# A change to a kernel

A Trainium2 kernel in raw Bass. Each change is traced through the code before it is run; then its result is given, and at the end why.

## The inputs

From the reference program:

~~~python
kernel_name = 'mk_pixart_seq_d4_seqx_r4_d05e4d'
~~~

The reference program's inputs, by name, type and shape:

~~~text
x: float32 [2, 1024, 256]
ctx_1024: float32 [2, 64, 256]
cond_1024: float32 [2, 256]
L0_xcond_Wq: float32 [256, 256]
L0_xcond_bq: float32 [256]
L0_xcond_Wkv: float32 [256, 512]
L0_xcond_bkv: float32 [512]
L0_xcond_Wp: float32 [256, 256]
L0_xcond_bp: float32 [256]
L0_xcond_Wss_q: float32 [256, 512]
L0_xcond_bss_q: float32 [512]
L0_xcond_Wss_kv: float32 [256, 512]
L0_xcond_bss_kv: float32 [512]
L1_xcond_ln_gamma: float32 [256]
L1_xcond_ln_beta: float32 [256]
L1_xcond_Wq: float32 [256, 256]
L1_xcond_Wk: float32 [256, 256]
L1_xcond_Wv: float32 [256, 256]
L1_xcond_router_W: float32 [768, 3]
L1_xcond_router_b: float32 [3]
L1_xcond_e_w1: float32 [3, 768, 512]
L1_xcond_e_b1: float32 [3, 512]
L1_xcond_e_w2: float32 [3, 512, 256]
L1_xcond_e_b2: float32 [3, 256]
L1_xcond_gate_w1: float32 [768, 256]
L1_xcond_gate_b1: float32 [256]
L1_xcond_gate_w2: float32 [256, 256]
L1_xcond_gate_b2: float32 [256]
L1_xcond_out_w: float32 [256, 256]
L1_xcond_out_b: float32 [256]
L2_xcond_W_mod: float32 [256, 1536]
L2_xcond_b_mod: float32 [1536]
L2_xcond_W_qkv: float32 [256, 768]
L2_xcond_b_qkv: float32 [768]
L2_xcond_W_proj: float32 [256, 256]
L2_xcond_b_proj: float32 [256]
L2_xcond_W_qc: float32 [256, 256]
L2_xcond_b_qc: float32 [256]
L2_xcond_W_kvc: float32 [256, 512]
L2_xcond_b_kvc: float32 [512]
L2_xcond_W_cproj: float32 [256, 256]
L2_xcond_b_cproj: float32 [256]
L2_xcond_W_mlp1: float32 [256, 1024]
L2_xcond_b_mlp1: float32 [1024]
L2_xcond_W_mlp2: float32 [1024, 256]
L2_xcond_b_mlp2: float32 [256]
L3_xcond_w_ada: float32 [256, 2304]
L3_xcond_b_ada: float32 [2304]
L3_xcond_w_qkv: float32 [256, 768]
L3_xcond_b_qkv: float32 [768]
L3_xcond_w_so: float32 [256, 256]
L3_xcond_b_so: float32 [256]
L3_xcond_w_q: float32 [256, 256]
L3_xcond_b_q: float32 [256]
L3_xcond_w_kv: float32 [256, 512]
L3_xcond_b_kv: float32 [512]
L3_xcond_w_co: float32 [256, 256]
L3_xcond_b_co: float32 [256]
L3_xcond_w_m1: float32 [256, 2048]
L3_xcond_b_m1: float32 [2048]
L3_xcond_w_m2: float32 [1024, 256]
L3_xcond_b_m2: float32 [256]
~~~

## The kernel

This version passes the check below. Parts that the changes do not touch are left out, as marked.

~~~python
from contextlib import ExitStack
import numpy as np
import concourse.bass as bass
import concourse.mybir as mybir
F32 = mybir.dt.float32
F32R = mybir.dt.float32r
ALU = mybir.AluOpType
ACT = mybir.ActivationFunctionType
X = mybir.AxisListType.X
P = 128
D = 256
KC = D // P
B = 2
L = 1024
T = L // P
NB = 2
TB = T // NB
BLK = TB * P
H = 16
HD = D // H
HC = P // HD
S = 64
SHIFT = 64
E = 3
RH = 512
MC = E * RH // P
HID = 1024
NC_HID = HID // P
TOPK = 16
VS = HD + 1
QK_SCALE = float(HD) ** -0.5
# ... lines 32 to 36 left out
M3_SH_SA, M3_SC_SA, M3_G_SA, M3_SH_CA, M3_SC_CA, M3_G_CA, M3_SH_ML, M3_SC_ML, M3_G_ML = range(20, 38, 2)
N_MOD = 38
M_BG = 38
# ... lines 40 to 42 left out
N_MC = 62
C_BQ0, C_BP0, C_BK0, C_GAMMA, C_BETA, C_GB2, C_OUTB = range(62, 76, 2)
C_BQ2, C_BK2, C_BQC, C_BKC, C_BCP, C_BM1 = 76, 78, 80, 82, 84, 86
C_BQ3, C_BK3, C_BQ3C, C_BK3C, C_BM13 = 94, 96, 98, 100, 102
C_COND, C_B2 = 118, 122
N_COL = 128
N_LN, N_Q, N_RES = 8, 3, 8
N_HT = 2 * N_LN + 2
NP = H // 2
N_RING = 2 + H * T + NP
# ... lines 53 to 59 left out
N_UNIT = T * KC
N_CU = NB * KC
# ... lines 62 to 70 left out
def build(nc, out, g):
    es = ExitStack()
    with es:
        base = (nc.sbuf_base + 63) // 64 * 64
        top = [base]
        def at(name, shape, dt, offset):
            return nc.alloc_sbuf_tensor_at(name, shape, dt, offset=offset)
        def keep(name, shape, dt=F32):
            size = int(np.prod(shape[1:])) * 4
            o = top[0]
            top[0] = o + (size + 31) // 32 * 32
            return at(name, shape, dt, o)
# ... lines 83 to 86 left out
        def sem(name):
            return es.enter_context(nc.semaphore(name))
        ident = keep("ident", [P, P])
        head_mask = keep("head_mask", [P, HC])
        ones_ctx = keep("ones_ctx", [P, 32])
        ones_win = keep("ones_win", [P, 2, 32])
        ones_pair = keep("ones_pair", [P, 2 * HD])
# ... lines 94 to 99 stand in the diff
        vb3 = keep("vb3", [P, D])
        rb = keep("rb", [P, E])
        colT = keep("colT", [P, N_COL])
        mod2 = keep("mod2", [P, B, N_MC])
        kT2 = keep("kT2", [P, 3, KC, B, S])
# ... lines 105 to 109 left out
        mod = keep("mod", [P, N_MC])
# ... lines 111 to 118 left out
        hT = keep("hT", [P, NB, KC, BLK])
# ... lines 120 to 124 left out
        mx = keep("mx", [P, 2, H])
# ... lines 126 to 133 left out
        RA = region(40 * 1024 + 64)
        RC1 = region(34 * 1024)
        RC2 = region(24 * 1024)
        RF = region(48 * 1024)
        assert top[0] <= nc.sbuf_usable_end, (top[0], nc.sbuf_usable_end)
        K1 = 1024
# ... lines 140 to 150 left out
        (wproj, wqc, wcp, wm1, wm2, wqkv3, wso, wq3, wco), e1 = weights(RC1, [
            ("wproj", [P, KC, D]), ("wqc", [P, KC, D]), ("wcp", [P, KC, D]), ("wm1", [P, KC, HID]),
            ("wm2", [P, NC_HID, D]), ("wqkv3", [P, KC, 3 * D]), ("wso", [P, KC, D]), ("wq3", [P, KC, D]),
            ("wco", [P, KC, D])])
        assert e1 <= RC2
        (w3a, w3b), e2 = weights(RC2, [("w3a", [P, KC, 2 * HID]), ("w3b", [P, NC_HID, D])])
# ... lines 157 to 173 left out
        qT = at("qT", [P, NB, KC, BLK], F32, RF + 8 * K1)
        oT = at("oT", [P, NB, KC, BLK], F32, RF + 8 * K1)
# ... lines 176 to 180 left out
        ctxT = at("ctxT", [P, 2, 4, BLK], F32, RF + 24 * K1)
        maxT = at("maxT", [P, NB, BLK], F32, RF + 42 * K1)
        m8 = at("m8", [P, 2, H, TOPK], F32, RF + 22 * K1)
        prob = at("prob", [P, 2, 1024], F32, RF + 24 * K1)
        probT = at("probT", [P, 2, HC, P], F32, RF + 32 * K1)
# ... lines 186 to 192 stand in the diff
        gT = at("gT", [P, NB, KC, BLK], F32, RC2 + 12 * K1)
        g1 = [at("g1_0", [P, KC, BLK], F32, RC2 + 20 * K1), at("g1_1", [P, KC, BLK], F32, RF + 24 * K1)]
        p1 = at("p1", [P, NB, TB, 2, S], F32, RF + 24 * K1)
        pT = at("pT", [E, NB, BLK], F32, RF + 28 * K1)
        p_bc = at("p_bc", [P, NB, E, BLK], F32, RF + 32 * K1)
# ... lines 198 to 220 left out
        w3b_hi = [at("w3b_hi0", [P, NC_HID // 2, D], F32R, RC1), at("w3b_hi1", [P, NC_HID // 2, D], F32R, RC1 + 22 * K1)]
        w3b_lo = at("w3b_lo", [P, NC_HID, D], F32R, RC2 + 16 * K1)
        hs3 = [at("hs3_0", [P, KC, BLK], F32R, RF + 44 * K1), at("hs3_1", [P, KC, BLK], F32R, RF + 32 * K1)]
        prod_lo = [at("prod_lo0", [P, 4, BLK], F32R, RA), at("prod_lo1", [P, 4, BLK], F32R, RF + 16 * K1)]
        prod_hi = [at("prod_hi0", [P, 4, BLK], F32R, RA + 8 * K1), at("prod_hi1", [P, 4, BLK], F32R, RF + 24 * K1)]
# ... lines 226 to 232 stand in the diff
        ra_ld, rc2_ld, out_stored = sem("ra_ld"), sem("rc2_ld"), [sem("out_stored0"), sem("out_stored1")]
        x_ld = [sem("x_ld0"), sem("x_ld1")]
        set_pe, set_act, set_dve, set_pool = sem("set_pe"), sem("set_act"), sem("set_dve"), sem("set_pool")
        mrow_done, mrow_copied = sem("mrow_done"), sem("mrow_copied")
        dve_step, ctx_var, ctx_rstd = sem("dve_step"), sem("ctx_var"), sem("ctx_rstd")
        begun = sem("begun")
        ve_ready, rstd_ready, xhat_ready = sem("ve_ready"), sem("rstd_ready"), sem("xhat_ready")
        ln_turned, hT_ready = sem("ln_turned"), sem("hT_ready")
        q_done, qT_ready = sem("q_done"), sem("qT_ready")
        kblk_ready, kpair_ready, cm_ready, cm_read, cm_turned, maxT_ready, cs_ready, cs_exp, csum_done, cpv_done, co_ready = (sem(n) for n in (
            "kblk_ready", "kpair_ready", "cm_ready", "cm_read", "cm_turned", "maxT_ready", "cs_ready", "cs_exp", "csum_done", "cpv_done", "co_ready"))
        ts_ready, ts_read, top_marked, top_sub, top_exp, top_ready, tp_turned, tpT_ready, tpv_done, to_ready, to_turned, toT_ready = (sem(n) for n in (
            "ts_ready", "ts_read", "top_marked", "top_sub", "top_exp", "top_ready", "tp_turned", "tpT_ready", "tpv_done", "to_ready", "to_turned", "toT_ready"))
        y_done, yT_ready, y_turned, x_final = sem("y_done"), sem("yT_ready"), sem("y_turned"), sem("x_final")
# ... lines 247 to 254 left out
        ot_turned, passed = sem("ot_turned"), sem("passed")
        fill_ld, spread_ld, mrow_ld = sem("fill_ld"), [sem(f"spread_ld{i}") for i in range(4)], [sem("mrow_ld0"), sem("mrow_ld1")]
        h1_done, h1_act, h1_ready, w2_done = (sem(n) for n in (
            "h1_done", "h1_act", "h1_ready", "w2_done"))
        h2_done, h2_ready, w22_done = sem("h2_done"), sem("h2_ready"), sem("w22_done")
        h3_done, h3_read, w32_done = sem("h3_done"), sem("h3_read"), sem("w32_done")
        w3_hi, w3_split, hs3_hi, hs3_lo, h3_hi = sem("w3_hi"), sem("w3_split"), sem("hs3_hi"), [sem("hs3_lo0"), sem("hs3_lo1")], sem("h3_hi")
        prod_pool, prod_dve, lo_pool, lo_dve = sem("prod_pool"), sem("prod_dve"), sem("lo_pool"), sem("lo_dve")
        v_done, v_ready, v2_clear = sem("v_done"), sem("v_ready"), sem("v2_clear")
        ring_ready, ring_read, hi_ready, lo_ready, full_done, full_ready = (sem(n) for n in (
            "ring_ready", "ring_read", "hi_ready", "lo_ready", "full_done", "full_ready"))
        st_ready, st_read, pv2_done, acc_read, mt_ready = (sem(n) for n in (
            "st_ready", "st_read", "pv2_done", "acc_read", "mt_ready"))
# ... lines 268 to 275 stand in the diff
        vectors = ("L0_xcond_bss_q", "L0_xcond_bss_kv", "L2_xcond_b_mod", "L3_xcond_b_ada", "L2_xcond_b_proj",
                   "L2_xcond_b_mlp2", "L3_xcond_b_so", "L3_xcond_b_co", "L3_xcond_b_m2", "L1_xcond_e_b1",
                   "L1_xcond_gate_b1", "L0_xcond_bq", "L0_xcond_bp", "L0_xcond_bkv", "L1_xcond_ln_gamma",
# ... lines 279 to 372 left out
        def _(pe):
            def linear(bank, w, m, src, each=None):
                for c in range(KC):
                    if each is not None:
                        pe.wait_ge(each[0], each[1] + c + 1)
                    ins = pe.matmul(ps[:, bank, :], w[:, c, m * P:(m + 1) * P], src[:, c, :],
                                    start=c == 0, stop=c == KC - 1)
                return ins
# ... lines 381 to 464 left out
            pe.wait_ge(set_dve, 7)
            with pe.Fori(0, B) as b:
                def keep_busy(bank, times):
                    for _ in range(times):
                        pe.matmul(ps[:, bank, :], filler[:, 0:P], filler[:, :], start=True, stop=True)
                def ln(i, k, bank=None):
                    bank = 4 * k if bank is None else bank
                    for t in range(TB):
                        pe.wait_ge(xhat_ready, b * 2 * N_LN * TB + (2 * i + k) * TB + t + 1)
# ... lines 474 to 482 stand in the diff
                        if o_wait is not None:
                            pe.wait_ge(*o_wait)
                        linear(bank, w, 0, src[:, k], each).then_inc(y_done, 1)
                        linear(bank + 1, w, 1, src[:, k]).then_inc(y_done, 1)
                    else:
                        bank = 4 * k if bank is None else bank
                        for c in range(KC):
                            if not whole or c == 0:
                                pe.wait_ge(yT_ready, b * 4 * N_RES + 2 * (2 * i + k) + (KC if whole else c + 1))
                            for t in range(TB):
                                ins = pe.transpose(ps[:, bank + t // 2, t % 2 * D + c * P:t % 2 * D + (c + 1) * P],
                                                   yT[:, k, c, t * P:(t + 1) * P], ident[:, :])
                                if c == KC - 1 and t % 2:
                                    ins.then_inc(y_turned, 1)
                def context_attention(i, norm, col, wq, step, w):
                    t0, h0, u0 = b * T + T // 2 * i, b * 2 * NB + NB * i, b * 2 * N_CU + N_CU * i
                    def token_scores(j):
                        if j % 2:
                            pe.wait_ge(cm_read, t0 + j)
                        for t in range(2 * j, 2 * j + 2):
                            for c in range(KC):
                                for r in range(4):
                                    rows, o = slice(32 * r, 32 * r + 32), t % 2 * D + c * P
# ... lines 506 to 513 left out
                    def key_scores(u):
# ... lines 515 to 519 left out
                        for r in range(4):
                            rows = slice(32 * r, 32 * r + 32)
# ... lines 522 to 524 left out
                        for r in range(4):
                            rows = slice(32 * r, 32 * r + 32)
# ... lines 527 to 864 left out
                for k in range(NB):
                    for m in range(NC_HID + 2):
# ... lines 867 to 876 left out
                        if k == 0 and m == 5:
                            ln(4, 1, bank=6)
                        if k == 1 and m == 4:
# ... lines 880 to 925 stand in the diff
                        for odd in range(2):
# ... lines 927 to 951 stand in the diff
                        pe.wait_ge(qT_ready, b * 2 * N_Q + 4 + t // TB + 1)
                    if t == 0:
                        pe.wait_ge(kblk_ready, b + 1)
                    else:
                        pe.wait_ge(ts_read, t0 + t)
                    for c in range(KC):
                        ins = pe.matmul(ps[:, c, :], qT[:, t // TB, c, t % TB * P:(t % TB + 1) * P],
                                        kblk[:, c, :, :].rearrange("p h s -> p (h s)"), start=True, stop=True)
# ... lines 960 to 968 stand in the diff
                            pe.wait_ge(to_ready, t0 + t)
                        for j in range(4):
                            ins = pe.transpose(ps[:, 2 + half, j * P:(j + 1) * P], prob3[:, t % 3, (4 * half + j) * P:(4 * half + j + 1) * P], ident[:, :])
# ... lines 972 to 1006 left out
                def down(n):
# ... lines 1008 to 1012 left out
                    hi = w3b_hi[m // 4][:, m % 4]
                    for j in range(KC):
                        cols = slice(j * P, (j + 1) * P)
                        for i, (w, part) in enumerate(((hi[:, cols], prod_hi), (w3b_lo[:, m, cols], prod_hi), (hi[:, cols], prod_lo))):
# ... lines 1017 to 1036 stand in the diff
                residual(6, 0, False, wco, (toT_ready, t0 + TB), bank=6)
                top_scores(6)
                residual(6, 0, True, bank=4)
# ... lines 1040 to 1084 left out
        def _(act):
            def affine(dst, src, scale, bias):
                return act.activation(dst, src, ACT.Identity, bias=bias, scale=scale)
# ... lines 1088 to 1097 left out
            for bb in range(B):
                for c in range(KC):
                    col = C_COND + bb * KC + c
# ... lines 1101 to 1122 left out
            with act.Fori(0, B) as b:
                act.wait_ge(begun, b + 1)
                def ln(i, k, cols, bank=None):
                    bank = 4 * k if bank is None else bank
                    act.wait_ge(ln_turned, b * 2 * N_LN + 2 * i + k + 1)
                    def evict(dst, c):
                        if cols is None:
                            return act.activation(dst, ps[:, bank + c, :], ACT.Copy)
                        table, scale, bias = cols
                        return affine(dst, ps[:, bank + c, :], table[:, scale + c:scale + c + 1], table[:, bias + c:bias + c + 1])
                    def high(c):
                        return hs1[:, k, c, :] if i == 1 else hs[:, k, 0, c, :] if i == 4 else hs3[k][:, c, :]
                    if i in (4, 7):
                        for c in range(KC):
                            evict(high(c), c).then_inc(hs2_hi if i == 4 else hs3_hi, 1)
                    for c in range(KC):
                        evict(hT[:, k, c, :], c).then_inc(hT_ready, 1)
                    if i == 1:
# ... lines 1141 to 1150 stand in the diff
                        if done is not None:
                            act.wait_ge(y_done, b * 24 + 2 * done + c + 1)
                        affine(yT[:, k, c, :], ps[:, bank + c, :], 1.0 if scale is None else mod[:, scale + c:scale + c + 1],
                               bias[:, c:c + 1]).then_inc(yT_ready, 1)
                def context_attention(i, norm, norm_cols, col, done, scale, bias, next_ln, cols):
                    h0, u0 = b * 2 * NB + NB * i, b * 2 * N_CU + N_CU * i
                    def maxima(k):
                        act.wait_ge(cm_turned, h0 + k + 1)
                        act.activation(maxT[:, k, :], ps[:, 6 * k, :], ACT.Copy).then_inc(maxT_ready, 1)
                    def exp(u):
                        act.wait_ge(cs_ready, u0 + u + 1)
                        if u >= 2:
                            act.wait_ge(cpv_done, u0 + u - 1)
                        for r in range(0, 4, 2):
                            act.activation(ctxT[:, u % 2, r:r + 2, :], ps[:, r:r + 2, :], ACT.Exp, scale=QK_SCALE).then_inc(cs_exp, 1)
# ... lines 1166 to 1228 left out
                u0 = b * N_RING
                keys, turned = [0], {}
# ... lines 1231 to 1259 left out
                for qk in range(2):
                    col = (C_BQ2, C_BK2)[qk] + 1
# ... lines 1262 to 1295 left out
                for n in range(NB * NC_HID):
# ... lines 1297 to 1307 left out
                    if n == NC_HID + 7:
                        ln(5, 0, (mod, M3_SC_SA, M3_SH_SA), 4)
                mlp_out(w22_done, 1, M_G_M, mod[:, M_BG + 2:M_BG + 2 + KC])
                def window_queries_keys(k):
                    for m in range(KC):
                        act.wait_ge(qk3_done, b * NB * 4 + 4 * k + m + 1)
# ... lines 1314 to 1343 stand in the diff
                    if t >= 3:
                        act.wait_ge(tp_turned, 2 * t0 + 2 * t - 4)
                    act.activation(prob3[:, t % 3, :], ps[:, 0:2, :].rearrange("p a n -> p (a n)"), ACT.Copy).then_inc(ts_read, 1)
                def exp(t):
                    act.wait_ge(top_sub, t0 + t + 1)
                    act.activation(prob3[:, t % 3, :], prob3[:, t % 3, :], ACT.Exp, scale=QK_SCALE).then_inc(top_exp, 1)
                def turned(t):
                    for half in range(2):
                        act.wait_ge(tp_turned, 2 * t0 + 2 * t + half + 1)
                        if t >= 2:
                            act.wait_ge(tpv_done, t0 + t - 1)
                        act.activation(probT[:, t % 2, 4 * half:4 * half + 4, :], ps[:, 2 + half, :].rearrange("p (j q) -> p j q", q=P), ACT.Copy).then_inc(tpT_ready, 1)
# ... lines 1356 to 1360 left out
                def hidden(n):
# ... lines 1362 to 1367 left out
                    col = C_BM13 + NC_HID + m
                    affine(up3[k][:, m % 4, :], ps[:, 5, :], 1.0, colT[:, col:col + 1]).then_inc(h3_read, 1)
                def product_hi(n):
# ... lines 1371 to 1374 left out
                        act.wait_ge(prod_dve, b * N_DVE3 + n + 1 - N_POOL3)
                    act.activation(prod_hi[k][:, m % 4, :], gate3[k][:, m % 4, :], ACT.Copy).then_inc(h3_hi, 1)
# ... lines 1377 to 1391 stand in the diff
                    top_copy(t + 2)
                    turned(t)
                outputs3(3)
                exp(4)
# ... lines 1396 to 1437 left out
        def _(dve):
            steps = [0]
            def link(ins):
                steps[0] += 1
                ins.then_inc(dve_step, 1)
                dve.wait_ge(dve_step, steps[0])
# ... lines 1444 to 1449 left out
            for v in range(2):
                dve.tensor_scalar(s_xh[:, v, :], s_ctx[:, :], s_st[:, 6:7], s_st[:, 10 + v:11 + v], ALU.subtract, ALU.mult)
            dve.tensor_copy(s_xh[:, 2, :], s_ctx[:, :]).then_inc(set_dve, 1)
# ... lines 1453 to 1458 stand in the diff
            link(dve.memset(v_ctx2[:, :, :, :, :], 0.0))
            dve.wait_ge(set_dve, 2)
            dve.wait_ge(set_pe, 3)
            def plus_biases(first, bank, lot, lots, chunks):
                n = lots * chunks
                rows = ps[:, bank, :].rearrange("p (q i s) -> p s i q", q=4, i=4)
# ... lines 1465 to 1514 left out
            with dve.Fori(0, B) as b:
                dve.sem_clear(dve_step)
                steps[0] = 0
                def statistics(i, k):
                    for t in range(TB):
                        ins = dve.bn_stats(st[:, k, t, :], x[:, TB * k + t, :])
                    link(ins)
                    for t in range(TB):
                        ins = dve.bn_aggr(mv[:, k, t, :], st[:, k, t, :])
                    link(ins)
                    dve.tensor_scalar(ve[:, k, :], mv[:, k, :, 1], EPS5 if i < 2 else EPS6, None, ALU.add).then_inc(ve_ready, 1)
                def normalise(i, k):
                    dve.wait_ge(rstd_ready, b * 2 * N_LN + 2 * i + k + 1)
                    for t in range(TB):
                        dve.tensor_scalar(xhat[:, TB * k + t, :], x[:, TB * k + t, :], mv[:, k, t, 0:1], rstd[:, k, t:t + 1], ALU.subtract, ALU.mult).then_inc(xhat_ready, 1)
                def residual(i, k, bank=None):
                    bank = 4 * k if bank is None else bank
                    for j in range(TB // 2):
                        dve.wait_ge(y_turned, b * 4 * N_RES + 2 * (2 * i + k) + j + 1)
                        two = x[:, TB * k + 2 * j:TB * k + 2 * j + 2, :].rearrange("p t d -> p (t d)")
                        ins = dve.tensor_tensor(two, two, ps[:, bank + j, :], ALU.add)
                    return ins
# ... lines 1537 to 1543 left out
                def build_keys(i):
                    for c in range(KC):
                        dve.tensor_tensor(kblk[:, c, :, :], kT[:, i, c, :].unsqueeze(1).broadcast_to([P, HC, S]),
                                                head_mask[:, :].unsqueeze(2).broadcast_to([P, HC, S]), ALU.mult)
                    dve.tensor_copy(vx[:, :, 0:2 * HD], v_ctx[:, i, :, :])
                    dve.tensor_copy(vx[:, :, 2 * HD:], ones_ctx[:, :].unsqueeze(1).broadcast_to([P, HC, 64 - 2 * HD])).then_inc(kblk_ready, 1)
# ... lines 1550 to 1563 left out
                def context_attention(i, step):
                    t0, u0 = b * T + T // 2 * i, b * 2 * N_CU + N_CU * i
# ... lines 1566 to 1726 left out
                u0 = b * N_RING
# ... lines 1728 to 1733 left out
                def low_parts(qk):
                    dve.wait_ge(hi_ready, b * 2 * KC + qk + 1)
                    col = (C_BQ2, C_BK2)[qk]
# ... lines 1737 to 1794 left out
                def add_v3(k):
                    dve.wait_ge(v3_done, b * NB + k + 1)
                    for j in range(2):
                        t = TB * k + 2 * j
                        for odd in range(2):
# ... lines 1800 to 1839 stand in the diff
                def taken_by_head(t):
                    return taken[:, t % 2, :].rearrange("p (h s) -> p h s", s=S)
                def best(t):
                    dve.wait_ge(ts_read, t0 + t + 1)
                    dve.sem_inc(passed, 1)
# ... lines 1845 to 1870 left out
                def times(n):
                    k, m = n // NC_HID, n % NC_HID
                    dve.wait_ge(h3_read, n0 + n + 1)
                    dve.tensor_tensor(gate3[k][:, m % 4, :], gate3[k][:, m % 4, :], up3[k][:, m % 4, :], ALU.mult).then_inc(prod_dve, 1)
                def product_lo(n):
                    k, m = n // NC_HID, n % NC_HID
                    dve.wait_ge(h3_hi, n0 + n + 1)
                    dve.tensor_tensor(prod_lo[k][:, m % 4, :], gate3[k][:, m % 4, :], prod_hi[k][:, m % 4, :].bitcast(F32), ALU.subtract).then_inc(lo_dve, 1)
                def add(k, bank):
                    link(residual(6, k, bank))
                    statistics(7, k)
                for t in range(T):
                    best(t)
# ... lines 1884 to 1894 stand in the diff
                    mask(t)
                divide(7)
# ... lines 1897 to 1915 left out
        def _(pool):
# ... lines 1917 to 1922 left out
            with pool.Fori(0, B) as b:
                def ln(i, blocks=range(NB)):
                    for k in blocks:
                        pool.wait_ge(ve_ready, b * 2 * N_LN + 2 * i + k + 1)
                        pool.tensor_tensor(rstd[:, k, :], ve[:, k, :], minus_half[:, :], ALU.pow).then_inc(rstd_ready, 1)
# ... lines 1928 to 1935 left out
                for i, (parts, w, dims) in enumerate(((w1p, w1, "p e c n -> p (e c n)"), (w2p, w2, "p m n -> p (m n)"))):
                    hi, lo, whole = (t[(slice(None),) * len(t.shape)].rearrange(dims) for t in (parts[0], parts[1], w))
# ... lines 1938 to 1995 left out
                def split3(i, hi, lo, whole):
                    pool.tensor_copy(hi, whole).then_inc(w3_hi, 1)
                    pool.wait_ge(w3_hi, b * 3 + i + 1)
                    pool.tensor_tensor(lo, whole, hi.bitcast(F32), ALU.subtract).then_inc(w3_split, 1)
                pool.wait_ge(rc2_ld, b * 32 + 32)
                pool.wait_ge(w_split, b * 2 + 2)
                pool.sem_inc(passed, 1)
                split3(0, w3ap[0][:, :, :], w3ap[1][:, :, :], w3a[:, :, :])
                pool.wait_ge(q_done, b * 4 * N_Q + 8)
                pool.sem_inc(passed, 1)
                split3(1, w3b_hi[0][:, :, :], w3b_lo[:, 0:NC_HID // 2, :], w3b[:, 0:NC_HID // 2, :])
                ln(4)
                ln(5, (0,))
                pool.wait_ge(h2_done, b * NB * NC_HID + NB * NC_HID)
                pool.sem_inc(passed, 1)
                pairs = v3[:, :, :, :].rearrange("p t (j o) d -> p (t j) o d", o=2)
# ... lines 2012 to 2027 stand in the diff
                    sc = prob3[:, t % 3, :].rearrange("p (h s) -> p h s", s=S)
                    pool.tensor_tensor(sc, sc, m8[:, t % 2, :, 0].unsqueeze(2).broadcast_to([P, H, S]), ALU.subtract).then_inc(top_sub, 1)
                def tokens3_lo(k):
                    pool.wait_ge(hT_ready, b * 2 * N_HT + 2 * (16 + k + 1))
                    pool.tensor_tensor(hTlo[:, k, :, :], hT[:, k, :, :], hs3[k][:, :, :].bitcast(F32), ALU.subtract).then_inc(hs3_lo[k], 1)
                n0 = b * NB * NC_HID
                def times(n):
                    pool.wait_ge(h3_read, n0 + n + 1)
                    pool.tensor_tensor(gate3[0][:, n % 4, :], gate3[0][:, n % 4, :], up3[0][:, n % 4, :], ALU.mult).then_inc(prod_pool, 1)
                def product_lo(n):
# ... lines 2038 to 2046 stand in the diff
                centre(5)
                tokens3_lo(0)
# ... lines 2049 to 2061 left out
def constants():
    row = np.arange(P)
    head_mask = (row[:, None] // HD == np.arange(HC)).astype(np.float32)
# ... lines 2065 to 2073 left out
    parity = (row[:, None] // HD % 2 == np.arange(2)).astype(np.float32)
    minus_max = np.zeros((P, KC, 2, S), np.float32)
    for c in range(KC):
        for odd in range(2):
            minus_max[2 * c + odd::32, c, odd] = -1
    minus_max = minus_max.reshape(P, KC, P)
# ... lines 2080 to 2095 left out
~~~

## The check

Each version is built for the chip and then run in the instruction-level simulator with its race detector on. The run must end, and the outputs must be finite and agree with the reference within bounds. A version can fail by a data race, a semaphore race, a deadlock, NaN or inf, wrong values, a read of memory that it has not written, or a refusal by the build. The simulator fills memory that was never written with NaN and refuses most reads of bytes that still belong to an earlier tile.

## Change 1, to the kernel above

~~~diff
--- before.py
+++ after.py
@@ -94,6 +94,7 @@
         parity = keep("parity", [P, 2])
         minus_max = keep("minus_max", [P, KC, P])
         mxw = keep("mxw", [P, T, P])
+        bk3 = keep("bk3", [P, 2, KC])
         minus_half = keep("minus_half", [P, TB])
         sel3 = keep("sel3", [E, E, P])
         vb2 = keep("vb2", [P, D])
@@ -186,7 +187,7 @@
         vx = at("vx", [P, HC, 64], F32, RF + 40 * K1)
         o_tok = at("o_tok", [P, 2, D], F32, RF + 42 * K1)
         wprobT = at("wprobT", [P, 2, HC, P], F32, RF + 32 * K1)
-        wkblk = at("wkblk", [P, 2, HC, P], F32, RF + 40 * K1)
+        maxW = at("maxW", [P, NB, BLK], F32, RF + 42 * K1)
         vw = at("vw", [P, N_VW], F32R, RC2)
         p1T = at("p1T", [P, NB, BLK], F32R, RC2 + 8 * K1)
         p1lo = at("p1lo", [S, NB, BLK], F32R, RF + 8 * K1)
@@ -226,7 +227,7 @@
         taken = at("taken", [P, 2, H * S], F32, RA + 16 * K1)
         prob3 = at("prob3", [P, 3, H * S], F32, RA + 24 * K1)
         v3 = at("v3", [P, T, H, 32], F32, RA)
-        kT3 = at("kT3", [P, NB, KC, BLK], F32, RA + 16 * K1)
+        kp3 = at("kp3", [P, NB, 2, KC, BLK], F32, RA + 16 * K1)
         ps = es.enter_context(nc.psum_tensor("ps", [P, 8, 512], F32))
         consts_ld, ident_ld, rows_ld, ctx_ld = sem("consts_ld"), sem("ident_ld"), sem("rows_ld"), sem("ctx_ld")
         s_mod_ld, s_kv_ld, s_l1_ld, rc1_ld = sem("s_mod_ld"), sem("s_kv_ld"), sem("s_l1_ld"), sem("rc1_ld")
@@ -268,8 +269,9 @@
         w_hi, w_split, hs_lo, h2_lo = sem("w_hi"), sem("w_split"), sem("hs_lo"), sem("h2_lo")
         qk3_done, qk3_ready, v3_done, v3_ready, v3_clear = (sem(n) for n in (
             "qk3_done", "qk3_ready", "v3_done", "v3_ready", "v3_clear"))
-        wk_ready, ws_ready, ws_read, wp_exp, wp_turned, wpT_ready, wpv_done, wo_ready = (sem(n) for n in (
-            "wk_ready", "ws_ready", "ws_read", "wp_exp", "wp_turned", "wpT_ready", "wpv_done", "wo_ready"))
+        wt_half = sem("wt_half")
+        wt_ready, wt_read, wm_turned, maxW_ready, ws_ready, wp_exp, wpv_done, wo_ready = (sem(n) for n in (
+            "wt_ready", "wt_read", "wm_turned", "maxW_ready", "ws_ready", "wp_exp", "wpv_done", "wo_ready"))
         block = es.enter_context(nc.Block())
         def rows(a):
             return a.rearrange("(k p) n -> p k n", p=P)
@@ -474,9 +476,10 @@
                         for c in range(KC):
                             ins = pe.transpose(ps[:, bank + c, t * P:(t + 1) * P], xhat[:, TB * k + t, c * P:(c + 1) * P], ident[:, :])
                     ins.then_inc(ln_turned, 1)
-                def query(i, k, ln_i, w):
-                    linear(4 * k + 2, w, 0, hT[:, k], (hT_ready, b * 2 * N_HT + 2 * (ln_i + k))).then_inc(q_done, 1)
-                    linear(4 * k + 3, w, 1, hT[:, k]).then_inc(q_done, 1)
+                def query(i, k, ln_i, w, bank=None):
+                    bank = 4 * k + 2 if bank is None else bank
+                    linear(bank, w, 0, hT[:, k], (hT_ready, b * 2 * N_HT + 2 * (ln_i + k))).then_inc(q_done, 1)
+                    linear(bank + 1, w, 1, hT[:, k]).then_inc(q_done, 1)
                 def residual(i, k, turn, w=None, o_wait=None, src=oT, bank=None, each=None, whole=False):
                     if not turn:
                         bank = 4 * k + 2 if bank is None else bank
@@ -880,46 +883,62 @@
                             residual(4, 0, True, bank=4, whole=True)
                         if k == 1 and m == 7:
                             ln(5, 0, bank=4)
-                def window_queries_keys(k):
-                    for m in range(2 * KC):
-                        linear(4 * k + m, wqkv3, m, hT[:, k], (hT_ready, b * 2 * N_HT + 2 * (12 + k)) if m == 0 else None).then_inc(qk3_done, 1)
-                        if k == 0 and m == 1:
-                            residual(4, 1, True)
+                u0 = b * N_UNIT
+                def window_linear(k, m):
+                    linear(4 * k + m, wqkv3, m, hT[:, k], (hT_ready, b * 2 * N_HT + 2 * (12 + k)) if m == 0 else None).then_inc(qk3_done, 1)
                 def window_v(k):
-                    pe.wait_ge(qk3_ready, b * NB + k + 1)
+                    if k == 1:
+                        pe.wait_ge(qk3_ready, b * NB + 2)
                     for t in range(TB):
                         for c in range(KC):
-                            ins = pe.matmul(ps[:, 4 * k + t // 2, t % 2 * D:(t % 2 + 1) * D], hT[:, k, c, t * P:(t + 1) * P],
+                            ins = pe.matmul(ps[:, 6 - 2 * k + t // 2, t % 2 * D:(t % 2 + 1) * D], hT[:, k, c, t * P:(t + 1) * P],
                                             wqkv3[:, c, 2 * D:3 * D], start=c == 0, stop=c == KC - 1)
                     ins.then_inc(v3_done, 1)
-                window_queries_keys(0)
-                window_v(0)
-                ln(5, 1)
-                u0 = b * N_UNIT
+                def window_tokens(u, part):
+                    t, c = u // KC, u % KC
+                    k, o = t // TB, t % TB * P
+                    bank = 2 * (u % 2) if u < TB * KC else 0
+                    if part == 1:
+                        pe.wait_ge(wt_half, u0 + u + 1)
+                    elif u == 0:
+                        pe.wait_ge(qk3_ready, b * NB + 1)
+                    elif u == TB * KC:
+                        pe.wait_ge(qk3_ready, b * NB + 2)
+                    if part == 0 and u > TB * KC:
+                        pe.wait_ge(wt_read, u0 + u)
+                    elif part == 0 and u >= 2:
+                        pe.wait_ge(wt_read, u0 + u - 1)
+                    for r in (part, 2 + part):
+                        rows = slice(32 * r, 32 * r + 32)
+                        ins = pe.matmul(ps[:, bank + r // 2, r % 2 * D:(r % 2 + 1) * D], qT[rows, k, c, o:o + P], kp3[rows, k, :, c, o:o + P], start=True, stop=True)
+                    ins.then_inc(wt_ready if part else wt_half, 1)
+                def window_turn_maxima(k):
+                    pe.wait_ge(wt_read, u0 + TB * KC * (k + 1))
+                    for t in range(TB):
+                        ins = pe.transpose(ps[:, 2 - 2 * k, t * P:(t + 1) * P], mxw[:, TB * k + t, :], ident[:, :])
+                    ins.then_inc(wm_turned, 1)
                 def window_scores(u):
                     t, c = u // KC, u % KC
-                    pe.wait_ge(wk_ready, u0 + u + 1)
+                    k, o = t // TB, t % TB * P
                     if u == 0:
-                        pe.wait_ge(v3_ready, b * NB + 1)
-                    if u >= 2:
-                        pe.wait_ge(ws_read, u0 + u - 1)
-                    for half in range(2):
-                        ins = pe.matmul(ps[:, 2 * (u % 2) + half, :], qT[:, t // TB, c, t % TB * P:(t % TB + 1) * P],
-                                        wkblk[:, u % 2, 4 * half:4 * half + 4, :].rearrange("p h s -> p (h s)"), start=True, stop=True)
+                        pe.wait_ge(v3_ready, b * NB + NB)
+                    else:
+                        pe.wait_ge(wp_exp, u0 + u)
+                    if u % (TB * KC) == 0:
+                        pe.wait_ge(maxW_ready, b * NB + k + 1)
+                    for odd in range(2):
+                        for r in range(4):
+                            rows = slice(32 * r, 32 * r + 32)
+                            pe.matmul(ps[:, 4 + r, odd * P:(odd + 1) * P], kp3[rows, k, odd, c, o:o + P], qT[rows, k, c, o:o + P], start=True, stop=False)
+                        for r in range(4):
+                            rows = slice(32 * r, 32 * r + 32)
+                            ins = pe.matmul(ps[:, 4 + r, odd * P:(odd + 1) * P], minus_max[rows, c, odd * S:odd * S + 1].broadcast_to([32, P]), maxW[rows, k, o:o + P], start=False, stop=True)
                     ins.then_inc(ws_ready, 1)
-                def window_turn(u):
+                def window_values(u):
+                    t, c = u // KC, u % KC
                     pe.wait_ge(wp_exp, u0 + u + 1)
                     if u == 0:
-                        pe.wait_ge(v3_ready, b * NB + NB)
                         pe.wait_ge(v3_clear, b + 1)
-                    else:
-                        pe.wait_ge(wpT_ready, u0 + u)
-                    for j in range(HC):
-                        ins = pe.transpose(ps[:, 4 + j // 4, j % 4 * P:(j % 4 + 1) * P], prob[:, u % 2, j * P:(j + 1) * P], ident[:, :])
-                    ins.then_inc(wp_turned, 1)
-                def window_values(u):
-                    t, c = u // KC, u % KC
-                    pe.wait_ge(wpT_ready, u0 + u + 1)
                     if u >= 2:
                         pe.wait_ge(wo_ready, u0 + u - 1)
                     for part in range(2):
@@ -927,25 +946,51 @@
                             for j in range(4):
                                 h = 2 * j + odd
                                 lhsT = v3[:, t, HC * c + h, :] if part == 0 else ones_win[:, odd, :]
-                                ins = pe.matmul(ps[32 * j:32 * j + 32, 6 + u % 2, part * P:(part + 1) * P], lhsT, wprobT[:, u % 2, h, :],
+                                ins = pe.matmul(ps[32 * j:32 * j + 32, 2 + u % 2, part * P:(part + 1) * P], lhsT, wprobT[:, u % 2, h, :],
                                                 start=odd == 0, stop=odd == 1)
                     ins.then_inc(wpv_done, 1)
-                window_scores(0)
-                window_scores(1)
-                window_queries_keys(1)
+                window_linear(0, 0)
+                window_linear(0, 1)
+                residual(4, 1, True)
+                window_linear(0, 2)
+                window_linear(0, 3)
+                window_v(0)
+                ln(5, 1)
+                window_tokens(0, 0)
+                window_tokens(1, 0)
+                window_tokens(0, 1)
+                window_tokens(1, 1)
+                pe.wait_ge(v3_ready, b * NB + 1)
+                for m in range(2 * KC):
+                    window_tokens(2 + m, 0)
+                    window_linear(1, m)
+                    window_tokens(2 + m, 1)
+                window_tokens(6, 0)
+                window_tokens(7, 0)
+                window_tokens(6, 1)
+                window_tokens(7, 1)
                 window_v(1)
-                window_turn(0)
+                window_tokens(8, 0)
+                window_turn_maxima(0)
+                window_tokens(8, 1)
                 for u in range(N_UNIT):
-                    if u + 2 < N_UNIT:
-                        window_scores(u + 2)
-                    window_values(u)
-                    if u + 1 < N_UNIT:
-                        window_turn(u + 1)
-                    if u == N_UNIT - 3:
-                        pe.wait_ge(ws_read, u0 + N_UNIT - 1)
+                    window_scores(u)
+                    if u + 9 < N_UNIT:
+                        window_tokens(u + 9, 0)
+                    if u:
+                        window_values(u - 1)
+                    if u + 9 < N_UNIT:
+                        window_tokens(u + 9, 1)
+                    if u == 7:
+                        window_turn_maxima(1)
+                    elif u == 9:
                         residual(5, 0, False, wso, (wo_ready, u0 + N_UNIT // 2), bank=0)
-                residual(5, 0, True, bank=2)
-                residual(5, 1, False, wso, (wo_ready, u0 + N_UNIT))
+                    elif u == 11:
+                        residual(5, 0, True, bank=0, whole=True)
+                    elif u == 14:
+                        ln(6, 0, bank=0)
+                query(2, 0, 14, wq3, bank=0)
+                window_values(N_UNIT - 1)
                 t0 = b * T
                 def top_scores(t):
                     if t % TB == 0:
@@ -960,9 +1005,7 @@
                     ins.then_inc(ts_ready, 1)
                 def top_turn(t):
                     pe.wait_ge(top_ready, t0 + t + 1)
-                    if t == 0:
-                        pe.wait_ge(qT_ready, b * 2 * N_Q + 6)
-                    else:
+                    if t:
                         pe.wait_ge(toT_ready, t0 + t)
                     for half in range(2):
                         if half and t:
@@ -1017,20 +1060,22 @@
                             ins = pe.matmul(ps[:, 6 * (1 - k) + j, :], w, part[k][:, m % 4, :],
                                             start=m == 0 and i == 0, stop=m == NC_HID - 1 and i == 2)
                     ins.then_inc(w32_done, 1)
-                ln(6, 0)
+                top_scores(0)
+                residual(5, 1, False, wso, (wo_ready, u0 + N_UNIT))
                 residual(5, 1, True)
-                query(2, 0, 14, wq3)
-                top_scores(0)
+                top_scores(1)
+                keep_busy(3, 8)
                 ln(6, 1)
                 query(2, 1, 14, wq3)
-                top_scores(1)
                 for t in range(TB):
-                    top_scores(t + 2)
-                    keep_busy(5, 4)
                     if t:
+                        top_scores(t + 2)
+                        keep_busy(5, 4)
                         top_turn_outputs(t - 1)
-                    keep_busy(5, 10)
+                        keep_busy(5, 10)
                     top_turn(t)
+                    if t == 0:
+                        top_scores(2)
                     top_values(t)
                 keep_busy(5, 4)
                 top_turn_outputs(3)
@@ -1141,10 +1186,11 @@
                         for c in range(KC):
                             ins = evict(high(c), c)
                         ins.then_inc(hs1_hi, 1)
-                def query(i, k, col):
+                def query(i, k, col, bank=None):
+                    bank = 4 * k + 2 if bank is None else bank
                     for c in range(KC):
                         act.wait_ge(q_done, b * 4 * N_Q + 2 * (2 * i + k) + c + 1)
-                        ins = affine(qT[:, k, c, :], ps[:, 4 * k + 2 + c, :], 1.0, colT[:, col + c:col + c + 1])
+                        ins = affine(qT[:, k, c, :], ps[:, bank + c, :], 1.0, colT[:, col + c:col + c + 1])
                     ins.then_inc(qT_ready, 1)
                 def residual(k, bank, scale, bias, done=None):
                     for c in range(KC):
@@ -1314,30 +1360,31 @@
                         affine(qT[:, k, m, :], ps[:, 4 * k + m, :], 1.0, colT[:, C_BQ3 + m:C_BQ3 + m + 1])
                     for m in range(KC):
                         act.wait_ge(qk3_done, b * NB * 4 + 4 * k + KC + m + 1)
-                        ins = affine(kT3[:, k, m, :], ps[:, 4 * k + KC + m, :], 1.0, colT[:, C_BK3 + m:C_BK3 + m + 1])
+                        for odd in range(2):
+                            ins = affine(kp3[:, k, odd, m, :], ps[:, 4 * k + KC + m, :], parity[:, odd:odd + 1], bk3[:, odd, m:m + 1])
                     ins.then_inc(qk3_ready, 1)
                 window_queries_keys(0)
                 ln(5, 1, (mod, M3_SC_SA, M3_SH_SA))
                 u0 = b * N_UNIT
+                def window_maxima(k):
+                    act.wait_ge(wm_turned, b * NB + k + 1)
+                    act.activation(maxW[:, k, :], ps[:, 2 - 2 * k, :], ACT.Copy).then_inc(maxW_ready, 1)
                 def window_exp(u):
-                    act.wait_ge(ws_read, u0 + u + 1)
-                    act.activation(prob[:, u % 2, :], prob[:, u % 2, :], ACT.Exp, scale=QK_SCALE).then_inc(wp_exp, 1)
-                def window_copy(u):
-                    act.wait_ge(wp_turned, u0 + u + 1)
+                    act.wait_ge(ws_ready, u0 + u + 1)
                     if u >= 2:
                         act.wait_ge(wpv_done, u0 + u - 1)
-                    act.activation(wprobT[:, u % 2, :, :], ps[:, 4:6, :].rearrange("p a (j q) -> p (a j) q", q=P), ACT.Copy).then_inc(wpT_ready, 1)
-                window_exp(0)
-                window_exp(1)
+                    act.activation(wprobT[:, u % 2, :, :].rearrange("p (r o) q -> p r (o q)", o=2), ps[:, 4:8, 0:2 * P], ACT.Exp, scale=QK_SCALE).then_inc(wp_exp, 1)
                 window_queries_keys(1)
-                window_copy(0)
+                window_maxima(0)
                 for u in range(N_UNIT):
-                    if u + 1 < N_UNIT:
-                        window_copy(u + 1)
-                    if u + 2 < N_UNIT:
-                        window_exp(u + 2)
-                for k in range(NB):
-                    residual(k, 6 * k, M3_G_SA, mod[:, M_BG + 4:M_BG + 4 + KC], 8 + k)
+                    window_exp(u)
+                    if u == 7:
+                        window_maxima(1)
+                    elif u == 9:
+                        residual(0, 0, M3_G_SA, mod[:, M_BG + 4:M_BG + 4 + KC], 8)
+                    elif u == 14:
+                        ln(6, 0, (mod, M3_SC_CA, M3_SH_CA), 0)
+                query(2, 0, C_BQ3C, 0)
                 t0 = b * T
                 def top_copy(t):
                     act.wait_ge(ts_ready, t0 + t + 1)
@@ -1377,15 +1424,14 @@
                 def mlp3_out(k):
                     act.wait_ge(w32_done, n0 + k * NC_HID + NC_HID)
                     residual(k, 6 * (1 - k), M3_G_ML, mod[:, M_BG + 8:M_BG + 8 + KC])
-                ln(6, 0, (mod, M3_SC_CA, M3_SH_CA))
-                query(2, 0, C_BQ3C)
                 top_copy(0)
+                residual(1, 6, M3_G_SA, mod[:, M_BG + 4:M_BG + 4 + KC], 9)
+                top_copy(1)
+                exp(0)
                 ln(6, 1, (mod, M3_SC_CA, M3_SH_CA))
                 query(2, 1, C_BQ3C)
-                top_copy(1)
+                turned(0)
                 top_copy(2)
-                exp(0)
-                turned(0)
                 for t in range(1, TB):
                     outputs3(t - 1)
                     exp(t)
@@ -1453,6 +1499,9 @@
             dve.wait_ge(set_pe, 1)
             dve.tensor_copy(colT[:, :], ps[:, 0, 0:N_COL]).then_inc(set_dve, 1)
             dve.wait_ge(consts_ld, 13 * 16)
+            dve.wait_ge(set_dve, 2)
+            for odd in range(2):
+                dve.tensor_scalar(bk3[:, odd, :], colT[:, C_BK3:C_BK3 + KC], parity[:, odd:odd + 1], None, ALU.mult)
             dve.wait_ge(ident_ld, 16)
             dve.tensor_copy(filler[:, :].rearrange("p (a q) -> p a q", q=P), ident[:, :].unsqueeze(1).broadcast_to([P, TB, P]))
             dve.memset(mxw[:, :, :], 0.0)
@@ -1800,40 +1849,41 @@
                             o = HD * odd
                             ins = dve.tensor_tensor(
                                 v3[:, t:t + 2, :, :].rearrange("p t (j o) d -> p t j o d", o=2)[:, :, :, odd, o:o + HD],
-                                ps[:, 4 * k + j, :].rearrange("p (t j d) -> p t j d", t=2, d=2 * HD)[:, :, :, o:o + HD],
+                                ps[:, 6 - 2 * k + j, :].rearrange("p (t j d) -> p t j d", t=2, d=2 * HD)[:, :, :, o:o + HD],
                                 vb3[:, :].rearrange("p (j d) -> p j d", d=2 * HD)[:, :, o:o + HD].unsqueeze(1).broadcast_to([P, 2, H // 2, HD]), ALU.add)
                     ins.then_inc(v3_ready, 1)
                 w0 = b * N_UNIT
-                def window_centre(u):
-                    dve.wait_ge(ws_ready, w0 + u + 1)
-                    sc = ps[:, 2 * (u % 2):2 * (u % 2) + 2, :].rearrange("p a (h s) -> p (a h) s", s=P)
-                    link(dve.tensor_reduce(mx[:, u % 2, 0:HC], sc, X, ALU.max))
-                    if u >= 2:
-                        dve.wait_ge(wp_turned, w0 + u - 1)
-                    dve.tensor_tensor(prob[:, u % 2, :].rearrange("p (h s) -> p h s", s=P), sc,
-                                      mx[:, u % 2, 0:HC].unsqueeze(2).broadcast_to([P, HC, P]), ALU.subtract).then_inc(ws_read, 1)
+                def window_maximum(u):
+                    t, c = u // KC, u % KC
+                    bank = 2 * (u % 2) if u < TB * KC else 0
+                    dve.wait_ge(wt_ready, w0 + u + 1)
+                    dve.tensor_reduce(mxw[:, t, :].rearrange("p (r n) -> p r n", r=4)[:, :, 2 * c:2 * c + 2],
+                                      ps[:, bank:bank + 2, :].rearrange("p a (g o s) -> p (a g) o s", g=2, o=2), X, ALU.max).then_inc(wt_read, 1)
                 def window_divide(u):
                     t, c = u // KC, u % KC
                     dve.wait_ge(wpv_done, w0 + u + 1)
                     r = rs[:, u % 2 * P:(u % 2 + 1) * P]
-                    link(dve.reciprocal(r, ps[:, 6 + u % 2, P:2 * P]))
-                    dve.tensor_tensor(oT[:, t // TB, c, t % TB * P:(t % TB + 1) * P], ps[:, 6 + u % 2, 0:P], r, ALU.mult).then_inc(wo_ready, 1)
+                    link(dve.reciprocal(r, ps[:, 2 + u % 2, P:2 * P]))
+                    dve.tensor_tensor(oT[:, t // TB, c, t % TB * P:(t % TB + 1) * P], ps[:, 2 + u % 2, 0:P], r, ALU.mult).then_inc(wo_ready, 1)
                 normalise(5, 1)
                 add_v3(0)
-                window_centre(0)
-                window_centre(1)
+                for u in range(TB * KC):
+                    window_maximum(u)
                 add_v3(1)
+                window_maximum(TB * KC)
                 for u in range(N_UNIT):
-                    if u + 2 < N_UNIT:
-                        window_centre(u + 2)
-                    window_divide(u)
-                link(residual(5, 0, 2))
-                statistics(6, 0)
-                normalise(6, 0)
-                link(residual(5, 1))
-                statistics(6, 1)
-                build_keys(2)
-                normalise(6, 1)
+                    if u:
+                        window_divide(u - 1)
+                    if u + 9 < N_UNIT:
+                        window_maximum(u + 9)
+                    if u == 10:
+                        build_keys(2)
+                    elif u == 11:
+                        link(residual(5, 0, 0))
+                        statistics(6, 0)
+                    elif u == 13:
+                        normalise(6, 0)
+                window_divide(N_UNIT - 1)
                 t0 = b * T
                 def scores_by_head(t):
                     return prob3[:, t % 3, :].rearrange("p (h s) -> p h s", s=S)
@@ -1884,11 +1934,16 @@
                     if t == TB + 1:
                         add(0, 4)
                     mark(t)
+                    if t == 0:
+                        link(residual(5, 1))
+                        statistics(6, 1)
                     if t in (TB, TB + 1):
                         divide(t - 1)
                     if t == TB + 1:
                         normalise(7, 0)
                     next_best(t)
+                    if t == 0:
+                        normalise(6, 1)
                     if t and t not in (TB, TB + 1):
                         divide(t - 1)
                     mark_next(t)
@@ -2012,16 +2067,10 @@
                 pool.memset(pairs[:, :, 0, HD:2 * HD], 0.0)
                 pool.memset(pairs[:, :, 1, 0:HD], 0.0).then_inc(v3_clear, 1)
                 ln(5, (1,))
-                u0 = b * N_UNIT
-                for u in range(N_UNIT):
-                    t, c = u // KC, u % KC
-                    if u % N_UNIT in (0, N_UNIT // 2):
-                        pool.wait_ge(qk3_ready, b * NB + t // TB + 1)
-                    if u >= 2:
-                        pool.wait_ge(ws_ready, u0 + u - 1)
-                    pool.tensor_tensor(wkblk[:, u % 2, :, :], kT3[:, t // TB, c, t % TB * P:(t % TB + 1) * P].unsqueeze(1).broadcast_to([P, HC, P]),
-                                       head_mask[:, :].unsqueeze(2).broadcast_to([P, HC, P]), ALU.mult).then_inc(wk_ready, 1)
-                ln(6)
+                pool.wait_ge(v3_ready, b * NB + NB)
+                pool.sem_inc(passed, 1)
+                split3(2, w3b_hi[1][:, :, :], w3b_lo[:, NC_HID // 2:, :], w3b[:, NC_HID // 2:, :])
+                ln(6, (0,))
                 t0 = b * T
                 def centre(t):
                     pool.wait_ge(top_marked, t0 + t + 1)
@@ -2038,9 +2087,7 @@
                     pool.wait_ge(h3_hi, n0 + n + 1)
                     pool.tensor_tensor(prod_lo[0][:, n % 4, :], gate3[0][:, n % 4, :], prod_hi[0][:, n % 4, :].bitcast(F32), ALU.subtract).then_inc(lo_pool, 1)
                 centre(0)
-                pool.wait_ge(v3_ready, b * NB + NB)
-                pool.sem_inc(passed, 1)
-                split3(2, w3b_hi[1][:, :, :], w3b_lo[:, NC_HID // 2:, :], w3b[:, NC_HID // 2:, :])
+                ln(6, (1,))
                 for t in range(1, 5):
                     centre(t)
                 ln(7, (0,))
~~~

### Trace

1. The diff, in order.
   - `bk3` is kept (16 bytes per partition). `wkblk` goes and `maxW` (4 KiB) comes at RF+42K.
   - `kT3` (8 KiB, RA+16K) becomes `kp3` (16 KiB, RA+16K to 32K). The window semaphores are replaced.
   - PE `query` gains a bank. The window section becomes token scores (banks 0-3), turned maxima (bank 2 or 0), transposed scores (4-7) and values (2, 3).
   - `window_v` moves to banks 6,7 and 4,5. Residual 5, `ln(6,0)` and query (2,0) move to banks 0,1 inside the loop.
   - The start of the top phase is reordered on PE, ACT, DVE and Pool. `top_turn(0)` loses its `qT_ready` wait.
   - DVE builds `bk3`, `build_keys(2)` moves to u=10, and Pool's `split3(2)` moves earlier.

2. New operands. `bk3` is written from `colT` after `wait_ge(set_dve, 2)` and the 13 constant loads, so both sources have landed. ACT computes k·parity + bk·parity, which is the head-masked key with its bias. `parity` and `bk3` are [P,1] columns, legal as scale and bias. Growth is 32 bytes.

3. Token scores: may two row tiles meet in one bank? For u=0, part 0 runs r=0 (bank 0) and r=2 (bank 1); part 1 runs r=1 (bank 0) and r=3 (bank 1). The Trainium skill's PSUM page says different row tiles may not write one bank at the same time. Part 1 waits `wt_half >= u0+u+1`, incremented by the r=2 matmul, and matmuls complete in order. The next part 0 waits `wt_read`: u=2 waits 1, u=7 waits 6, u=8 waits 7 (unit 6, the last user of banks 0,1), and u=9 waits 9 (unit 8). The question closes.

4. Maxima. `(a g) o s` gives [P,4,2,128], reduced to [P,4,2] in `mxw` columns 32r+2c+o. That matches `minus_max[2*c+odd::32, c, odd] = -1`; the other columns were zeroed by a memset. `window_turn_maxima(0)` waits `wt_read` 8 and writes bank 2; ACT reads it and increments `maxW_ready`. `window_scores(0)` waits for that, so values in bank 2 come after. Turn 1 waits 16; `window_maximum(15)` is in DVE trip 6, before PE's u=7. `window_scores(8)` waits `maxW_ready` 2, and ACT issues `window_maxima(1)` between exp 7 and exp 8.

5. Transposed scores. Bank 4+r sees only row tile r within the window scores. Each start/stop group closes before the second half's start clears the bank's bits, and cleared bits leave data alone. Before u=0, `v3_ready` 2 covers DVE's read of banks 4,5. PE's earlier `qk3_ready` 2 covers ACT's read of banks 6,7. Later units wait `wp_exp`. The exp output [P,4,256] maps r,o to head 2r+o, the index values use as `2 * j + odd`. Correct.

6. The `window_linear`/`window_v` banks. `window_linear(1,0)` enters bank 4 once `hT_ready` shows chunk 0 evicted; m=1 enters bank 5 after chunk 1. Banks 6,7 follow `v3_ready` 1. `window_v(1)` waits `qk3_ready` 2. `window_v(0)` has no such wait, but it writes banks 6,7, after `residual(4,1,True)` waited for ACT's eviction of the MLP output. Its `hT` input was waited for by the linear.

7. Cyclic waits in the loop? At u=1, PE needs exp 0 and `wt_read` 10; DVE did `window_maximum(9)` in trip 0. DVE's divide 0 needs values 0, issued before tokens(10,1). In general tokens(u+9,0) needs maximum u+8, behind divide u-2, whose values PE issued one trip earlier. At u=9 residual 5 needs `wo_ready` 8; divide 7 sits in DVE trip 8 and values 7 was issued at PE's u=8. At u=11, values 10 precedes the turn. `normalise(6,0)` at 13 precedes `ln(6,0)` at 14. At the end, query (2,0) needs ACT's `ln(6,0)`, which precedes exp 15. No cycle.

8. Banks 0,1 after the tokens. Turn 1 in bank 0 is read before `maxW_ready` 2, then comes y. The turn with `whole=True` waits both `yT_ready`, DVE's addition precedes `xhat_ready`, `hT_ready` guards each query bank, and `qT_ready` guards `top_scores(0)`.

9. Overlap of `kp3` with `prob3` (RA+24K to 36K) and `taken` (RA+16K to 24K). `top_copy(0)` waits `ts_ready`, from matmuls after `window_scores(15)`, so every read of `kp3` is over; DVE's `taken` follows `ts_read`. `oT` shares `qT`: divide u follows scores u on the same tile, and query (2,0) overwrites block 0 only after residual (5,0) read it. `maxW` at 42K to 46K misses `wprobT` and `vx`.

10. Earlier `build_keys(2)`. `vx` is RF+40K to 42K, unused by the new window code. The placement of `kblk` is among the left-out lines; no printed line puts it on a live window tensor.

11. `split3(2)` writes RC1+22K to 26K, part of `wqkv3` (22K to 28K). `v3_ready` 2 follows every `wqkv3` read. The count `b*3+2+1` is unchanged and its low part still overlays its own source.

12. Top start. Does `top_turn(0)` without `qT_ready` 6 reach live banks? It writes banks 2,3, whose last readers were divides 14 and 15, covered by `wo_ready` 16. `top_values(0)` depends on `turned(0)`, which ACT issues after query (2,1); its bank read is therefore over. Filler in bank 3 is likewise after `wo_ready` 16.

13. Reordered waits. DVE at t=0 does mark, residual 5,1, statistics, next_best, normalise. Pool does `centre(0)` and then `ln(6,(1,))`, so `top_marked` must be incremented before DVE's `normalise`. The body of `mark` is left out; the name fits, and of `m8` centring needs only `m8[..., 0]`. ACT's `exp(0)` then precedes `ln(6,1)`, which needs `xhat` from DVE without needing the exp. PE issues `top_scores(1)` before `ln(6,1)`, so `top_copy(1)` finds its data. `top_scores(2)` waits `ts_read` 2, satisfied.

14. Forecast. No printed line yields a fault. The riskiest access is the pair of row tiles sharing a token-score bank, closed by `pe.wait_ge(wt_half, u0 + u + 1)`. The remaining doubt lies in the unseen `kblk`, `xhat` and `yT` addresses and the `mark` body. A pass is expected.

Verdict before the run: it passes the check (chance of passing: 77 in 100).

### Result

The version passed the check. It also gave the right result on a Trainium2 chip.

## Why change 1 passed

A near version failed with a data race:

~~~text
PsumBankConflict: PSUM bank conflict (core 0): PE WRITE(ps) and the earlier PE WRITE(ps) both use PSUM bank 0, partitions 0-31, and nothing orders them: the earlier instruction is PE instruction #2399 and engine PE is only synchronized with PE instructions through #2382. PSUM collision: two Tensor Engine matmuls from different row tiles (stationary operands at SBUF partitions 0 and 32, tiling mode 32x128) write the same PSUM bank quadrant (partitions 0-127 and 0-127) without ordering. The PE array runs different row tiles of one tiling mode concurrently; on trn2 this is NRT error 1004 (PSUM_COLLISION) at 4 or more fp32 columns per matmul and silently wrong sums at 1-2 columns.
[cut]
~~~

From that version to this one:

~~~diff
--- before.py
+++ after.py
@@ -270,4 +270,5 @@
         qk3_done, qk3_ready, v3_done, v3_ready, v3_clear = (sem(n) for n in (
             "qk3_done", "qk3_ready", "v3_done", "v3_ready", "v3_clear"))
+        wt_half = sem("wt_half")
         wt_ready, wt_read, wm_turned, maxW_ready, ws_ready, wp_exp, wpv_done, wo_ready = (sem(n) for n in (
             "wt_ready", "wt_read", "wm_turned", "maxW_ready", "ws_ready", "wp_exp", "wpv_done", "wo_ready"))
@@ -894,20 +895,22 @@
                                             wqkv3[:, c, 2 * D:3 * D], start=c == 0, stop=c == KC - 1)
                     ins.then_inc(v3_done, 1)
-                def window_tokens(u):
+                def window_tokens(u, part):
                     t, c = u // KC, u % KC
                     k, o = t // TB, t % TB * P
                     bank = 2 * (u % 2) if u < TB * KC else 0
-                    if u == 0:
+                    if part == 1:
+                        pe.wait_ge(wt_half, u0 + u + 1)
+                    elif u == 0:
                         pe.wait_ge(qk3_ready, b * NB + 1)
                     elif u == TB * KC:
                         pe.wait_ge(qk3_ready, b * NB + 2)
-                    if u > TB * KC:
+                    if part == 0 and u > TB * KC:
                         pe.wait_ge(wt_read, u0 + u)
-                    elif u >= 2:
+                    elif part == 0 and u >= 2:
                         pe.wait_ge(wt_read, u0 + u - 1)
-                    for r in (0, 2, 1, 3):
+                    for r in (part, 2 + part):
                         rows = slice(32 * r, 32 * r + 32)
                         ins = pe.matmul(ps[:, bank + r // 2, r % 2 * D:(r % 2 + 1) * D], qT[rows, k, c, o:o + P], kp3[rows, k, :, c, o:o + P], start=True, stop=True)
-                    ins.then_inc(wt_ready, 1)
+                    ins.then_inc(wt_ready if part else wt_half, 1)
                 def window_turn_maxima(k):
                     pe.wait_ge(wt_read, u0 + TB * KC * (k + 1))
@@ -954,21 +957,29 @@
                 window_v(0)
                 ln(5, 1)
-                window_tokens(0)
-                window_tokens(1)
+                window_tokens(0, 0)
+                window_tokens(1, 0)
+                window_tokens(0, 1)
+                window_tokens(1, 1)
                 pe.wait_ge(v3_ready, b * NB + 1)
                 for m in range(2 * KC):
+                    window_tokens(2 + m, 0)
                     window_linear(1, m)
-                    window_tokens(2 + m)
-                window_tokens(6)
-                window_tokens(7)
+                    window_tokens(2 + m, 1)
+                window_tokens(6, 0)
+                window_tokens(7, 0)
+                window_tokens(6, 1)
+                window_tokens(7, 1)
                 window_v(1)
-                window_tokens(8)
+                window_tokens(8, 0)
                 window_turn_maxima(0)
+                window_tokens(8, 1)
                 for u in range(N_UNIT):
                     window_scores(u)
+                    if u + 9 < N_UNIT:
+                        window_tokens(u + 9, 0)
                     if u:
                         window_values(u - 1)
                     if u + 9 < N_UNIT:
-                        window_tokens(u + 9)
+                        window_tokens(u + 9, 1)
                     if u == 7:
                         window_turn_maxima(1)
~~~

The place most likely to break is `window_tokens`. It writes `ps[:, bank + r // 2, ...]`, so stationary rows at partitions 0 and 32 (r=0, r=1) share one bank, and rows at 64 and 96 (r=2, r=3) share the next.

The PSUM skill page forbids two row tiles writing one bank at the same time, and the message states the same.

The near version ran `for r in (0, 2, 1, 3)` with no wait inside a unit. Its message names bank 0 and stationary operands at partitions 0 and 32, which fits r=0 and r=1 of one unit. Which unit is not printed; likely an even one or one from 8 on, since only those use bank 0. PE issue order did not count as order there.

This version runs r=0 and r=2 as part 0, whose last matmul increments `wt_half`. Part 1 (r=1, r=3) starts behind `pe.wait_ge(wt_half, u0 + u + 1)`. The TensorE skill page says matmuls complete in program order, so the r=2 increment covers r=0 too.

Reuse of the bank by a later unit is held by the `wt_read` waits in part 0. `window_scores` is safe differently: row tile r writes only bank `4 + r`, and units are separated by `wp_exp`.

The simulator and the chip run both passed; no chip run of the near version is shown.

The trace in hindsight. Step 3 decided it, and the near version's message confirms the hazard that it closed.

Step 1 is false in "Residual 5, `ln(6,0)` and query (2,0) move to banks 0,1 inside the loop". Only residual (5,0) and `ln(6,0)` run in the loop on banks 0 and 1. Query (2,0) is issued after the loop, and residual (5,1) is also after it, in its default banks: 6 and 7 for the linear, 4 and 5 for the turn.

Step 6 on `window_v(0)`, step 10 on `kblk`, step 12 on the bank of `top_values(0)` and step 13 on where `top_marked` is incremented rested on left-out lines. The clean run settles these doubts as far as the check reaches, including the `kblk`, `xhat` and `yT` doubt of step 14.

To carry over. When K=32 matmuls from different start partitions are packed into shared PSUM banks, list row tile against bank for each pair and require a completion wait or an explicit drain between two row tiles of one tiling mode that write the same PSUM bank quadrant. Issue order on PE does not supply it.
